# A change to a kernel

A Trainium2 kernel in Tile. Each change is traced through the code before it is run; then its result is given, and at the end why.

## The inputs

From the reference program:

~~~python
kernel_name = 'mk_adj_resnorm_d2_adj_512_70ba11'
def setup_inputs(seed: int = 0):
    np.random.seed(seed)
    _w = jnp.asarray
    def _rec_inputs():
        import jax
        import jax.numpy as jnp
        _gk = jax.random.key(seed)
        x = -0.0005207 + 1.001 * jax.random.normal(jax.random.fold_in(_gk, 1), (64, 256, 512), jnp.float32)
        _a = jax.random.bernoulli(jax.random.fold_in(_gk, 2), 0.0625, (64, 256, 256))
        _a = jnp.logical_or(_a, jnp.eye(256, dtype=bool))
        _af = _a.astype(jnp.float32)
        adj = _af
        _nm = jnp.ones((64, 256), dtype=bool)
        nodemask = _nm
        return x, adj, nodemask
    x, adj, nodemask = _rec_inputs()
    def _L0_gnn_setup():
        import jax, jax.numpy as jnp
        import numpy as np
        N = 4096
        F_IN = 512
        UNITS = 64
        HEADS = 8
        NEG_BIG = -10000000000.0
        key = jax.random.key(seed)
        ks = jax.random.split(key, 7)
        X = jax.random.normal(ks[0], (1, N, F_IN), dtype=jnp.float32)
        A = (jax.random.uniform(ks[1], (1, N, N)) < 0.008).astype(jnp.float32)
        A = jnp.maximum(A, jnp.eye(N, dtype=jnp.float32)[None])
        glorot = lambda k, shp: jax.random.uniform(k, shp, jnp.float32, -1.0, 1.0) * jnp.sqrt(6.0 / (shp[-2] + shp[-1]))
        W = glorot(ks[2], (HEADS, F_IN, UNITS))
        b = jnp.zeros((HEADS, UNITS), dtype=jnp.float32)
        a_self = glorot(ks[3], (HEADS, UNITS, 1))[..., 0]
        a_neigh = glorot(ks[4], (HEADS, UNITS, 1))[..., 0]
        return {'X': X, 'A': A, 'W': W, 'b': b, 'a_self': a_self, 'a_neigh': a_neigh}
    _L0_gnn_all = _L0_gnn_setup()
    _L0_gnn_in = {k: v for k, v in _L0_gnn_all.items() if k in ('W', 'b', 'a_self', 'a_neigh', )}
    del _L0_gnn_all
    def _L1_gnn_setup():
        import jax, jax.numpy as jnp
        import numpy as np
        HEADS = 8
        DIM_HEAD = 64
        LA = 0.33
        LD = 0.33
        LG = 0.33
        key = jax.random.key(seed)
        ks = jax.random.split(key, 6)
        B, N, D = (4, 1024, 512)
        inner = HEADS * DIM_HEAD
        x = jax.random.normal(ks[0], (B, N, D), jnp.float32)
        mask = jax.random.uniform(ks[1], (B, N)) < 0.9
        adjacency_mat = (jax.random.uniform(ks[2], (B, N, N)) < 0.05).astype(jnp.float32)
        distance_mat = jax.random.uniform(ks[3], (B, N, N), jnp.float32) * 5.0
        W_qkv = jax.random.normal(ks[4], (D, inner * 3), jnp.float32) * 0.02
        W_out = jax.random.normal(ks[5], (inner, D), jnp.float32) * 0.02
        b_out = jnp.zeros((D,), jnp.float32)
        return {'x': x, 'mask': mask, 'adjacency_mat': adjacency_mat, 'distance_mat': distance_mat, 'W_qkv': W_qkv, 'W_out': W_out, 'b_out': b_out}
    _L1_gnn_all = _L1_gnn_setup()
    _L1_gnn_in = {k: v for k, v in _L1_gnn_all.items() if k in ('W_qkv', 'W_out', 'b_out', )}
    del _L1_gnn_all
    return {
        "x": x,
        "adj": adj,
        "nodemask": nodemask,
        "L0_gnn_W": _L0_gnn_in["W"],
        "L0_gnn_b": _L0_gnn_in["b"],
        "L0_gnn_a_self": _L0_gnn_in["a_self"],
        "L0_gnn_a_neigh": _L0_gnn_in["a_neigh"],
        "L1_gnn_W_qkv": _L1_gnn_in["W_qkv"],
        "L1_gnn_W_out": _L1_gnn_in["W_out"],
        "L1_gnn_b_out": _L1_gnn_in["b_out"],
    }
~~~

## The kernel

This version passes the check below. Parts that the changes do not touch are left out, as marked.

~~~python
from contextlib import ExitStack
import concourse.bass as bass
import concourse.tile as tile
from concourse import mybir
from concourse.masks import make_identity
from concourse._compat import with_exitstack
FT = mybir.dt.float32
BF = mybir.dt.bfloat16
U8 = mybir.dt.uint8
AF = mybir.ActivationFunctionType
ALU = mybir.AluOpType
AX = mybir.AxisListType
@with_exitstack
def kernel_body(
    ctx: ExitStack,
    tc: tile.TileContext,
    x: bass.AP,
    adj: bass.AP,
    nodemask: bass.AP,
    w0: bass.AP,
    b0: bass.AP,
    a_self: bass.AP,
# ... lines 23 to 27 left out
):
    nc = tc.nc
    P = 128
    NB, N, F = x.shape
    H, _, U = w0.shape
    T = N // P
    C = F // P
    HG = H // 2
    UA = U + 1
    UX = U + 2
    W = 6
    R = W * (H - 1) + 1
    NEG = 1e10
    HIDE = 2.0**100
    TINY = 1e-30
    LA = 0.33
    L_BOTH = 0.33
    EPS = 1e-5
    consts = ctx.enter_context(tc.tile_pool(name="consts", bufs=1))
    io = ctx.enter_context(tc.tile_pool(name="io", bufs=3))
    work = ctx.enter_context(tc.tile_pool(name="work", bufs=2))
    small = ctx.enter_context(tc.tile_pool(name="small", bufs=4))
    dram = ctx.enter_context(
        tc.tile_pool(name="dram", bufs=3, space=bass.MemoryType.DRAM)
    )
    psum = ctx.enter_context(
        tc.tile_pool(name="psum", bufs=2, space=bass.MemoryType.PSUM)
    )
    def ps_tile(shape, name):
        return psum.tile(shape, FT, tag="mm", name=name, bufs=4)
    matmul = nc.tensor.matmul
    def halved(dst, lhsT, rhs, **flags):
        for r in range(2):
            cols = slice(r * (P // 2), (r + 1) * (P // 2))
            matmul(dst[cols], lhsT[:, cols], rhs, **flags)
    def transpose(dst, src):
        nc.tensor.transpose(dst, src, ident[: src.shape[0], : src.shape[0]])
    traced, last = set(), {}
    def in_order():
        new = []
        for ins in reversed(nc.cur_bb.bb.instructions):
            if ins.name in traced:
                break
            traced.add(ins.name)
            new.append(ins)
        for ins in reversed(new):
            if ins.engine in last:
                tc.add_manual_dep(
                    ins,
                    last[ins.engine],
                    mybir.DependencyInfo(
                        mybir.DependencyClass.NoSync, mybir.DependencyReason.DATA
                    ),
                    reason="order of the source",
                )
            last[ins.engine] = ins.name
    C2, F2 = C // 2, F // 2
    X, XB, ADJB, MROW = {}, {}, {}, {}
    B = 32
    Q = P // B
    def load_blocks(dst, src):
        for q in range(Q):
            nc.sync.dma_start(
                dst[q * B : (q + 1) * B],
                src.rearrange("(k r) (c q s) -> q r c k s", r=B, q=Q, s=B)[q],
            )
    def transpose_blocks(dst, src):
        nc.vector.transpose(
            dst.rearrange("p c n -> p (c n)"), src.rearrange("p c k s -> p (c k s)")
        )
    def load(b):
        XB[b] = io.tile([P, C, N // B, B], FT, tag="xb", name=f"xb_{b}", bufs=1)
        load_blocks(XB[b], x[b])
    def load_adj(b):
        ADJB[b] = io.tile([P, T, N // B, B], FT, tag="adj", name=f"adj_{b}", bufs=1)
        load_blocks(ADJB[b], adj[b])
        MROW[b] = io.tile([P, N], U8, tag="mask", name=f"mask_{b}", bufs=4)
        nc.sync.dma_start(MROW[b], nodemask[b].partition_broadcast(P))
    def load_rows(b):
        X[b] = io.tile([P, T, F], FT, tag="hb", name=f"x_{b}", bufs=1)
        nc.sync.dma_start(X[b], x[b].rearrange("(t p) f -> p t f", p=P))
    wo_sb = consts.tile([P, 7, C2, F2], FT, name="wo_sb")
# ... lines 110 to 112 left out
    X[0] = io.tile([P, T, F], FT, tag="hb", name="x_0", bufs=1)
    for t in range(T):
        nc.sync.dma_start(X[0][:, t, :], x[0, t * P : (t + 1) * P, :])
    wf_sb = consts.tile([P, 7, C2, HG, UX], FT, name="wf_sb")
    wf12 = work.tile([P, C2, HG, UX], FT, tag="p", name="wf12", bufs=5)
    wf = [[wf_sb[:, 0], wf12], [wf_sb[:, 1], wf_sb[:, 2]]]
    def load_wf(engine, g):
        for c in range(C):
            engine.dma_start(
                wf[c // C2][g][:, c % C2, :, :U],
                w0[g * HG : (g + 1) * HG, c * P : (c + 1) * P, :].rearrange("h p u -> p h u"),
            )
    load_wf(nc.scalar, 0)
    load_wf(nc.sync, 1)
    mask_sb = io.tile([NB, N], U8, tag="mask", name="mask_sb", bufs=4)
    nc.sync.dma_start(mask_sb, nodemask)
    sel = work.tile([H, H + 1, P], FT, tag="rb", name="sel", bufs=1)
    nc.vector.memset(sel[:, H, :], 1.0)
    rowmask = consts.tile([P, NB // B, N // B, B], FT, name="rowmask")
    load_adj(0)
    b0_bc = consts.tile([P, H, UX], FT, name="b0_bc")
    nc.vector.memset(b0_bc, 0.0)
    nc.sync.dma_start(
        b0_bc[:, :, :U], b0.rearrange("h u -> (h u)").partition_broadcast(P)
    )
    wqk_sb = consts.tile([P, 7, C2, F], FT, name="wqk_sb")
    wv_sb = consts.tile([P, 7, C2, F2], FT, name="wv_sb")
    bo_bc = consts.tile([P, F], FT, name="bo_bc")
    ident = consts.tile([P, P], FT, name="ident")
# ... lines 142 to 145 left out
    eps = consts.tile([P, 1], FT, name="eps")
    nc.vector.memset(eps, EPS)
    neg = consts.tile([P, 1], FT, name="neg")
    nc.vector.memset(neg, -NEG)
    ones = consts.tile([P, P // 4], FT, name="ones")
    nc.vector.memset(ones, 1.0 / LA)
    mhalf = consts.tile([P, T], FT, name="mhalf")
    nc.vector.memset(mhalf, -0.5)
    maskz = io.tile([NB, N], FT, tag="y", name="maskz", bufs=1)
    hide = consts.tile([P, T, NB], FT, name="hide")
    m33 = consts.tile([P, T, NB], FT, name="m33")
    MASK = {}
    def masks(step):
        if step == 0:
            maskf = work.tile([NB, N], FT, tag="adjT", name="maskf", bufs=1)
            nc.vector.tensor_copy(maskf, mask_sb)
            nc.vector.transpose(maskz, maskf)
            pm = MASK["pm"] = psum.tile([P, T, NB], FT, tag="sc", name="pm", bufs=2)
            for t in range(T):
                transpose(pm[:, t, :], maskf[:, t * P : (t + 1) * P])
        else:
            pm = MASK.pop("pm")
            nc.vector.tensor_scalar(hide, pm, -1.0, HIDE, op0=ALU.add, op1=ALU.mult)
            nc.vector.tensor_scalar_mul(m33, pm, L_BOTH)
        in_order()
    def right_factors(w, w12, steps=range(4)):
        w11, w21, w22, m1, m2, m3, m4 = (w[:, i] for i in range(7))
        for i in steps:
            if i == 0:
                nc.vector.tensor_add(m3, w22, w12)
            elif i == 1:
                nc.vector.tensor_sub(m2, m3, w11)
            elif i == 2:
                nc.vector.tensor_sub(m1, w11, w12)
            else:
                nc.vector.tensor_sub(m4, w21, m2)
        in_order()
    def load_rowmask():
        for g in range(NB // B):
            for k in range(Q):
                nc.sync.dma_start(
                    rowmask[k * B : (k + 1) * B, g].rearrange("p i b -> p (i b)"),
                    maskz[g * B : (g + 1) * B, :],
                )
    def load_wo():
        wo12 = work.tile([P, C2, F2], FT, tag="pT", name="wo12", bufs=4)
        parts = w_out.rearrange("(k c p) (g f) -> k g p c f", k=2, p=P, g=2)
        for dst, k, g in ((wo_sb[:, 0], 0, 0), (wo12, 0, 1), (wo_sb[:, 1], 1, 0), (wo_sb[:, 2], 1, 1)):
            nc.sync.dma_start(dst, parts[k, g])
        return wo12
    def load_weights1():
        wk1 = work.tile([P, C2, F], FT, tag="p", name="wk1", bufs=5)
        wv12 = work.tile([P, C2, F2], FT, tag="both", name="wv12", bufs=4)
        parts = w_qkv.rearrange("(k c p) (h s u) -> s k c p h u", k=2, p=P, s=3, u=U)
        def get(dst, s, k, heads=slice(0, H)):
            for c in range(C2):
                nc.sync.dma_start(
                    dst[:, c].rearrange("p (h u) -> p h u", u=U), parts[s, k, c][:, heads]
                )
        get(wqk_sb[:, 0], 0, 0)
        get(wqk_sb[:, 1], 0, 1)
        get(wk1, 1, 0)
        get(wqk_sb[:, 6], 1, 1)
        get(wv_sb[:, 0], 2, 0, slice(0, HG))
        get(wv12, 2, 0, slice(HG, H))
        get(wv_sb[:, 1], 2, 1, slice(0, HG))
        get(wv_sb[:, 2], 2, 1, slice(HG, H))
        def combine(part):
            q1, q2, s1, s2, s3, s4, k2 = (wqk_sb[:, i] for i in range(7))
            if part == 0:
                nc.vector.tensor_add(s1, wk1, k2)
            elif part == 4:
                nc.vector.tensor_sub(s2, s1, q1)
            elif part == 1:
                nc.vector.tensor_sub(s3, q1, wk1)
            elif part == 2:
                nc.vector.tensor_sub(s4, q2, s2)
            else:
                right_factors(wv_sb, wv12)
                return
            in_order()
        return combine
    k1, k2 = slice(0, C2), slice(C2, C)
    n1, n2 = slice(0, P), slice(P, N)
    def left_factors(sums, hT, which=(0, 2, 1, 3)):
        t1, t2, t3, t4 = (sums[:, i] for i in range(4))
        for i in which:
            if i == 0:
                nc.vector.tensor_sub(t1, hT[:, k1, n2], hT[:, k1, n1])
            elif i == 1:
                nc.vector.tensor_sub(t2, hT[:, k2, n2], t1)
            elif i == 2:
                nc.vector.tensor_sub(t3, hT[:, k2, n2], hT[:, k1, n2])
            else:
                nc.vector.tensor_sub(t4, hT[:, k2, n1], t2)
    BANK = dict(p1="chain", p6="chain", p7="chain", p4="chain", p2="alone", p5="pair", p3="pair")
    FIRST = ("p1", "p2", "p5")
    COPIES = dict(p1=11, p6=12, p7=22, p4=21)
    ADDED = {11: "alone", 22: "pair", 12: "pair"}
    def seven(name, shape, matmuls, out):
        banks = {}
        def product(p):
# ... lines 248 to 260 left out
            if p in COPIES:
                nc.scalar.copy(out[COPIES[p]], dst)
        def add(i):
            nc.vector.tensor_add(out[i], banks[ADDED[i]], out[i])
        return product, add
# ... lines 266 to 282 left out
    class LayerNorm:
        def __init__(self, src, b, what):
            self.src = src
            self.sums, self.nmean, self.rstd, self.shift = (
                small.tile([P, T], FT, tag=name, name=f"{name}_{what}_{b}")
                for name in ("sums", "nmean", "rstd", "shift")
            )
        def mean(self, ts=slice(0, T)):
            nc.gpsimd.tensor_scalar_mul(self.nmean[:, ts], self.sums[:, ts], -1.0 / F)
        def squares(self, ts=slice(0, T), whole=None):
            for t in range(ts.start, ts.stop):
                junk = small.tile([P, F], BF, tag="junk", name="junk", bufs=1)
# ... lines 295 to 309 left out
            nc.gpsimd.tensor_mul(self.shift[:, ts], self.nmean[:, ts], rstd)
        def apply(self, ts=slice(0, T)):
            for t in range(ts.start, ts.stop):
                nc.scalar.activation(
                    self.src[:, t, :],
                    self.src[:, t, :],
                    AF.Identity,
                    bias=self.shift[:, t : t + 1],
                    scale=self.rstd[:, t : t + 1],
                )
    V0, GB, CCOL, AT, CT = {}, {}, {}, {}, {}
    WA = {}
    def attention_vectors(g):
        if g == 0:
            WA["psum"] = psum.tile([P, 2, 2, HG, U], FT, tag="sc", name="pa_bc", bufs=2)
            WA["sbuf"] = io.tile([P, 2, 2, HG, U], FT, tag="x1", name="a_bc", bufs=1)
        for k in range(2):
            cols = slice(g * HG * U, (g + 1) * HG * U)
            matmul(
                WA["psum"][:, k, g].rearrange("p h u -> p (h u)"),
                sel[0:1, H, :],
                arow[:, k, cols],
                start=True,
                stop=True,
            )
        nc.scalar.copy(WA["sbuf"][:, :, g], WA["psum"][:, :, g])
        in_order()
    def logit_weights(g, c, step):
        w = wf[c // C2][g][:, c % C2]
        on_pool = c % 2 or (g and c)
        if step == 0:
            prod = WA[g, c] = work.tile(
                [P, 2, HG, U], FT, tag="pT", name=f"prod_{g}_{c}", bufs=4
            )
            engine, src = (nc.gpsimd, "sbuf") if on_pool else (nc.vector, "psum")
            engine.tensor_mul(
                prod, w[:, :, :U].unsqueeze(1).to_broadcast([P, 2, HG, U]), WA[src][:, :, g]
            )
        else:
            nc.vector.tensor_reduce(
                w[:, :, U:].rearrange("p h s -> p s h"), WA.pop((g, c)), AX.X, ALU.add
            )
        in_order()
    XT, XC = {}, {}
    def turned(b):
        def transposes():
            XT[b] = work.tile([P, C, N], FT, tag="xT", name=f"xT_{b}")
            transpose_blocks(XT[b], XB[b])
        def sums():
            XC[b] = work.tile([P, 4, C2, P], FT, tag="xC", name=f"xC_{b}", bufs=1)
            left_factors(XC[b], XT[b])
        return dict(xT=transposes, xC=sums)
    def proj0(b):
        if b == 0:
            XT[b] = work.tile([P, C, N], FT, tag="xT", name=f"xT_{b}")
        xT, xC = XT[b], XC.get(b)
        V0[b] = work.tile([P, T, H, UX], FT, tag="v0", name=f"v0_{b}", bufs=1)
        if b > 1:
            gb = work.tile([P, H, N + 1], FT, tag="gb", name=f"gb_{b}", bufs=1)
            GB[b] = [gb[:, h, :N] for h in range(H)]
        CCOL[b] = small.tile([P, T, H], FT, tag="ccol", name=f"ccol_{b}", bufs=2)
        pa = work.tile([P, T, N], FT, tag="adjT", name=f"adjT_{b}", bufs=1)
        FAR = {}
        def far(part=None):
            if part != 1:
                AT[b] = work.tile([P, T, N], FT, tag="at", name=f"at_{b}", bufs=1)
                nc.scalar.activation(AT[b], pa, AF.Exp, bias=neg, scale=NEG)
            if part == 0:
                return
            FAR[0] = work.tile([P, T, N], FT, tag="far", name=f"far_{b}", bufs=1)
            nc.scalar.activation(FAR[0], pa, AF.Exp, scale=-1.0)
            mrow = small.tile([P, N], FT, tag="mf", name=f"mf_{b}", bufs=1)
            nc.scalar.copy(mrow, MROW[b])
            FAR[1] = mrow
        def shared(part=None):
            mrow = FAR[1]
            if part != 1:
                CT[b] = work.tile([P, T, N], FT, tag="ct", name=f"ct_{b}", bufs=3)
                nc.vector.tensor_add(CT[b], pa, FAR[0])
                FAR[2] = work.tile([P, N], FT, tag="far", name=f"even_{b}", bufs=1)
# ... lines 390 to 406 left out
        def from_rows():
            for t in range(T):
                pt = ps_tile([P, C, P], f"pt_{b}_{t}")
                for c in range(C):
                    transpose(pt[:, c, :], X[b][:, t, c * P : (c + 1) * P])
                nc.scalar.copy(xT[:, :, t * P : (t + 1) * P], pt)
        def rows():
# ... lines 414 to 424 left out
            grow = small.tile([R, N + 1], FT, tag="grow", name=f"grow_{b}", bufs=1)
            nb = small.tile([R, 1], FT, tag="nb", name=f"nb_{b}", bufs=2)
# ... lines 427 to 429 left out
        def broadcast(part):
# ... lines 431 to 439 left out
            gs = dram.tile([H, N + 1], FT, tag="gs", name=f"gs_{b}")
            nc.sync.dma_start(gs, grow[0:R:W])
            nc.sync.dma_start(
                gb.rearrange("p h n -> p (h n)"),
                gs.rearrange("h n -> (h n)").partition_broadcast(P),
            )
        ROW = {}
        def maxima(part=None):
            if part == 1:
                ROW["max"] = ps_tile([P, H], f"pn_{b}")
                matmul(ROW["max"], sel[:, H, :], ROW["diag"], start=True, stop=True)
                return
            if b == 0:
                ps = psum.tile([H, 2, N], FT, tag="sc", name=f"pr_{b}", bufs=2)
            else:
                ps = ps_tile([H, 2, N], f"pr_{b}")
            for s in range(2):
                for t in range(T):
                    transpose(ps[:, s, t * P : (t + 1) * P], V0[b][:, t, :, U + s])
            grow = small.tile([H, N + 1], FT, tag="grow", name=f"grow_{b}", bufs=1)
            nb = small.tile([H, 1], FT, tag="nb", name=f"nb_{b}", bufs=2)
            nc.vector.tensor_reduce(grow[:, N : N + 1], ps[:, 1, :], AX.X, ALU.max)
            nc.vector.tensor_scalar_mul(nb, grow[:, N : N + 1], -0.8)
            nc.scalar.activation(grow[:, :N], ps[:, 0, :], AF.Exp, bias=nb, scale=-0.8)
            diag = small.tile([H, H], FT, tag="diag", name=f"diag_{b}", bufs=1)
            nc.vector.tensor_scalar_mul(diag, ident[:H, :H], grow[:, N : N + 1])
            ROW.update(rows=grow, diag=diag)
        def factors(part=None):
            grow = ROW["rows"]
            if part != 1:
                nc.vector.tensor_scalar(
                    grow[:, :N], grow[:, :N], 1.0, TINY, op0=ALU.min, op1=ALU.max
                )
                GB[b] = []
            h = HG if part == 1 else 0
            while h < (HG if part == 0 else H):
                n = 2 if b == 0 and h < HG else HG
                if n == 2:
                    pg = ps_tile([P, n, N], f"pg_{b}_{h}")
                else:
                    pg = psum.tile([P, n, N], FT, tag="sc", name=f"pg_{b}_{h}", bufs=2)
                for k in range(n):
                    matmul(pg[:, k, :], sel[:, h + k, :], grow[:, :N], start=True, stop=True)
                    GB[b].append(pg[:, k, :])
                h += n
        def columns():
            nd = small.tile([P, T, H], FT, tag="nd", name=f"nd_{b}", bufs=2)
            nc.vector.tensor_sub(
                nd,
                V0[b][:, :, :, U + 1],
                (gb[:, :, N] if b > 1 else ROW["max"])
                .unsqueeze(1)
                .to_broadcast([P, T, H]),
            )
            nc.scalar.activation(CCOL[b], nd, AF.Exp, scale=0.8)
            nc.scalar.activation(V0[b][:, :, :, U], nd, AF.Exp, scale=0.2)
        def halves(t, g):
            return V0[b][:, t, g * HG : (g + 1) * HG]
        product, add = None, None
        if b > 1:
# ... lines 500 to 506 left out
            )
        def bias():
            nc.vector.tensor_add(
                V0[b], V0[b], b0_bc.unsqueeze(1).to_broadcast([P, T, H, UX])
            )
        PF = {}
        def features(t, g, c=None):
            if c is None or c == 0:
                PF[t, g] = ps_tile([P, HG, UX], f"pf_{b}_{t}_{g}")
            for c in range(C) if c is None else (c,):
                halved(
                    PF[t, g],
                    xT[:, c, t * P : (t + 1) * P],
                    wf[c // C2][g][:, c % C2],
                    start=(c == 0),
                    stop=(c == C - 1),
                )
        cols = U if b == 0 else UX
        def logits(t, g):
            nc.vector.tensor_copy(halves(t, g)[:, :, U:], PF[t, g][:, :, U:])
        def copied(t, g):
            nc.vector.tensor_add(
                halves(t, g)[:, :, :cols],
                PF.pop((t, g))[:, :, :cols],
                b0_bc[:, g * HG : (g + 1) * HG, :cols],
            )
        def scaled(h):
            for t in range(T):
                nc.scalar.activation(
                    V0[b][:, t, h, :U],
                    V0[b][:, t, h, :U],
                    AF.Copy,
                    scale=V0[b][:, t, h, U : U + 1],
                )
        return dict(
            copied=copied,
            logits=logits,
            maxima=maxima,
            factors=factors,
            product=product,
            add=add,
            bias=bias,
            xT_rows=from_rows,
            aT=lambda: transpose_blocks(pa, ADJB[b]),
            rows=rows,
            broadcast=broadcast,
# ... lines 553 to 558 left out
    X1, NORM = {}, {}
    def attend0(b):
        pT = {}
        def weights(h):
            tag = "pT" if h < HG else "both" if b > 1 or h > HG + 1 else "p"
            if (b, h) == (0, H - 1):
                pT[h] = work.tile([P, T, N], FT, tag="rec1", name=f"pT_{b}_{h}", bufs=1)
            else:
                pT[h] = work.tile(
# ... lines 568 to 578 left out
        AV = {}
        def product(g, t):
            if t == 0:
                AV[g] = psum.tile([P, T, F], FT, tag="sc", name=f"av0_{b}_{g}", bufs=2)
# ... lines 583 to 597 left out
        def rec0(g):
            REC0[g] = small.tile([P, T, HG], FT, tag="rec", name=f"rec0_{b}_{g}")
            av = AV[g][:, :, : HG * UA].rearrange("p t (h u) -> p t h u", u=UA)
            nc.vector.reciprocal(REC0[g], av[:, :, :, U])
        def norm0(g, t):
            if b not in X1:
                X1[b] = io.tile([P, T, F], FT, tag="x1", name=f"x1_{b}", bufs=1)
            av = AV[g][:, t, : HG * UA].rearrange("p (h u) -> p h u", u=UA)
            if b < 1:
                rec = small.tile([P, HG], FT, tag="rec", name=f"rec0_{b}_{g}_{t}")
                nc.vector.reciprocal(rec, av[:, :, U])
                s = slice(g * HG * U, (g + 1) * HG * U)
                nc.vector.tensor_mul(
                    X1[b][:, t, s].rearrange("p (h u) -> p h u", u=U),
                    av[:, :, :U],
                    rec.unsqueeze(2).to_broadcast([P, HG, U]),
                )
                return
            for k in range(HG):
                h = g * HG + k
                nc.scalar.activation(
                    X1[b][:, t, h * U : (h + 1) * U],
                    av[:, k, :U],
                    AF.Copy,
                    scale=REC0[g][:, t, k : k + 1],
                )
        def end(ts=slice(0, T)):
            if ts.start == 0:
                NORM["l0", b] = LayerNorm(X1[b], b, "l0")
# ... lines 627 to 650 left out
    def proj1(b):
        hT = work.tile([P, C, N], FT, tag="xT", name=f"hT_{b}")
        hC = work.tile([P, 4, C2, P], FT, tag="hC", name=f"hC_{b}", bufs=1)
        QK[b] = work.tile([P, HG, 2, N], FT, tag="qk", name=f"qk_{b}", bufs=1)
        V1[b] = work.tile([P, T, H, U], FT, tag="v1", name=f"v1_{b}")
        if b > 1:
            hb = io.tile([P, C, N // B, B], FT, tag="hb", name=f"hb_{b}", bufs=1)
        HS[b] = dram.tile([N, F], FT, tag="hs", name=f"hs_{b}", bufs=4)
# ... lines 659 to 668 left out
        qk, qk_add = seven(
            f"pq_{b}",
            [P, HG, P],
            lambda p, d: [
                (d[:, g, :], wqk_sb[:, left[p], c, g * P : (g + 1) * P], right[p][:, c])
                for g in range(HG)
# ... lines 675 to 696 left out
        def rows_to_blocks():
            nc.sync.dma_start(HS[b].rearrange("(t p) f -> p t f", p=P), X1[b])
            if b > 1:
                load_blocks(hb, HS[b])
        def transposes():
            transpose_blocks(hT, hb)
        PT = {}
        def from_rows(t):
            ph = ps_tile([P, C, P], f"ph_{b}_{t}")
            for c in range(C):
                transpose(ph[:, c, :], X1[b][:, t, c * P : (c + 1) * P])
            nc.scalar.copy(hT[:, :, t * P : (t + 1) * P], ph)
# ... lines 709 to 718 left out
    PROBS, REC = {}, {}
    def softmax1(b):
        PROBS[b] = [
            work.tile([P, 2, T, N], FT, tag="p", name=f"p_{b}_{g}", bufs=5)
# ... lines 723 to 725 left out
        PZ = {}
        def scores(g, part=None):
# ... lines 728 to 732 left out
            else:
                pz = psum.tile([P, 2, T, N], FT, tag="sc", name=f"pz_{b}_{g}", bufs=2)
# ... lines 735 to 763 left out
        def pairs(g):
            p = PROBS[b][g]
            both[g] = work.tile([P, 2, N], FT, tag="both", name=f"both_{b}_{g}", bufs=4)
            nc.vector.scalar_tensor_tensor(
                both[g], p[:, :, 0, :], TINY, p[:, :, 1, :], op0=ALU.add, op1=ALU.add
            )
        def sums(pd, g):
            for r in range(2):
                k = 2 * (g % 2) + r
                matmul(
                    pd[k * 32 : (k + 1) * 32, g // 2, :],
                    ones,
                    both[g][:, r, :],
                    start=True,
                    stop=True,
                    tile_position=(0, 32 * k),
                )
        PD = {}
        def row_sums():
            pd = ps_tile([P, 2, N], f"pd_{b}")
            for g in range(HG):
                sums(pd, g)
            PD[0] = pd
        def invert(step=None):
            K = 2 * N // B
            if step in (None, 0):
                zd = PD["blocks"] = work.tile([P, K, B], FT, tag="far", name=f"zd_{b}", bufs=1)
# ... lines 791 to 794 left out
            if step in (None, 1):
                inv = PD["inv"] = small.tile([P, K], FT, tag="inv", name=f"inv_{b}", bufs=2)
# ... lines 797 to 806 left out
        def inverted():
            zd = PD["blocks"]
            rec = work.tile([P, 2, N], FT, tag="rec1", name=f"rec1_{b}", bufs=1)
# ... lines 810 to 815 left out
            REC[b] = work.tile([P, 4, 2, N], FT, tag="rb", name=f"rb_{b}", bufs=1)
            rs = dram.tile([4, 2, N], FT, tag="rs", name=f"rs_{b}")
# ... lines 818 to 823 left out
    Y, WO = {}, {}
    def attend1(b):
        if b < NB - 1:
            oT = work.tile([P, C, N], FT, tag="oT", name=f"oT_{b}", bufs=1)
        else:
            oT = work.tile([P, C, N], FT, tag="xC", name=f"oT_{b}", bufs=1)
        av = {}
        def weights(g, step=None):
            p, k = PROBS[b][g], 2 * (g % 2)
            if step != 1:
# ... lines 834 to 859 left out
        def rows_again():
            tag = "y" if b < NB - 2 else "hb"
            Y[b] = io.tile([P, T, F], FT, tag=tag, name=f"y_{b}", bufs=1)
            nc.sync.dma_start(Y[b], HS[b].rearrange("(t p) f -> p t f", p=P))
        def sum_up(po, t):
# ... lines 865 to 875 left out
            if b == NB - 1:
                NORM["l1", b].mean(slice(t, t + 1))
        def squares(*ts):
            if b < NB - 1 and not (ts and ts[0].start):
                NORM["l1", b].mean()
            NORM["l1", b].squares(*ts)
        SEVEN = {}
        def half_blocks(part):
# ... lines 884 to 886 left out
            SEVEN["sums"] = oC = work.tile([P, 4, C2, P], FT, tag="xC", name=f"oC_{b}", bufs=1)
            left_factors(oC, oT, (0, 2, 1))
            SEVEN["o"] = o = io.tile([P, T, F], FT, tag="xb", name=f"o_{b}", bufs=1)
# ... lines 890 to 901 left out
        LAST = {}
        def last_values():
            raw = psum.tile([P, HG, N], FT, tag="sc", name="raw", bufs=2)
# ... lines 905 to 916 left out
            common = psum.tile([P, HG, N], FT, tag="sc", name="common", bufs=2)
# ... lines 918 to 927 left out
            sel = work.tile([P, Q, U], FT, tag="gb", name="heads", bufs=1)
# ... lines 929 to 946 left out
        def residual():
            if b == NB - 1:
                Y[b] = X1[b]
            nc.vector.tensor_add(
                Y[b], Y[b], bo_bc.unsqueeze(1).to_broadcast([P, T, F])
            )
        def project(t):
# ... lines 954 to 964 left out
            sum_up(po, t)
        def store(ts=None):
            if ts is not None:
                NORM["l1", b].apply(ts)
                nc.sync.dma_start(
                    out[b].rearrange("(t p) f -> p t f", p=P)[:, ts], Y[b][:, ts]
                )
                return
            NORM.pop(("l1", b)).apply()
            nc.sync.dma_start(out[b].rearrange("(t p) f -> p t f", p=P), Y[b])
# ... lines 975 to 992 left out
    S = {}
    def do(stage, b, step, *args):
        if 0 <= b < NB:
            if (stage, b) not in S:
                S[stage, b] = stages[stage](b)
            S[stage, b][step](*args)
            in_order()
    def start():
        tiles = [slice(t, t + 1) for t in range(T)]
        attention_vectors(0)
        logit_weights(0, 0, 0)
        logit_weights(0, 1, 0)
        logit_weights(0, 0, 1)
        logit_weights(0, 2, 0)
        attention_vectors(1)
        logit_weights(0, 3, 0)
        do("proj0", 0, "xT_rows")
        logit_weights(0, 1, 1)
        logit_weights(0, 2, 1)
        masks(0)
        logit_weights(0, 3, 1)
        logit_weights(1, 1, 0)
        logit_weights(1, 0, 0)
        logit_weights(1, 0, 1)
        masks(1)
        for g in range(2):
            for c in range(C):
                if g == 1 and c:
                    if c > 1:
                        logit_weights(1, c, 0)
                    logit_weights(1, c, 1)
                for t in range(T):
                    do("proj0", 0, "features", t, g, c)
        for g in range(2):
            for t in range(T):
                do("proj0", 0, "logits", t, g)
        do("proj0", 0, "aT")
        do("proj0", 0, "far", 0)
        load_adj(1)
        do("proj0", 0, "maxima")
        do("proj0", 0, "copied", 0, 0)
        do("proj0", 0, "maxima", 1)
        do("proj0", 0, "factors", 0)
        do("proj0", 0, "columns")
        do("proj0", 0, "copied", 1, 0)
        do("proj0", 0, "factors", 1)
        for h in range(HG):
            do("proj0", 0, "scaled", h)
            do("attend0", 0, "weights", h)
        do("proj0", 0, "far", 1)
        for t in range(T):
            do("attend0", 0, "product", 0, t)
        do("turned", 1, "xT")
        load(2)
        do("proj0", 0, "copied", 0, 1)
        do("proj0", 0, "copied", 1, 1)
        for h in range(HG, H):
            do("proj0", 0, "scaled", h)
            do("attend0", 0, "weights", h)
        for t in range(T):
            do("proj0", 1, "features", t, 0)
        for t in range(T):
            do("attend0", 0, "product", 1, t)
        for t in range(T):
            do("proj0", 1, "features", t, 1)
        for t in range(T):
            for g in range(2):
                do("attend0", 0, "norm0", g, t)
            do("attend0", 0, "end", tiles[t])
            do("attend0", 0, "squares", tiles[t])
        do("attend0", 0, "norm", tiles[0])
        do("attend0", 0, "norm", tiles[1])
        do("proj0", 1, "copied", 0, 0)
        do("proj0", 1, "copied", 1, 0)
        do("proj0", 0, "shared", 0)
        do("proj0", 1, "copied", 0, 1)
        do("proj0", 1, "aT")
        do("proj0", 1, "copied", 1, 1)
        do("proj0", 1, "maxima")
# ... lines 1072 to 1075 left out
        do("proj0", 1, "maxima", 1)
        do("proj0", 1, "columns")
        do("proj1", 0, "qk", "p1")
        do("proj0", 1, "factors", 0)
        do("proj0", 0, "shared", 1)
        do("proj0", 1, "far")
        load_adj(2)
        combine_weights1(0)
        combine_weights1(4)
        do("proj1", 0, "qk", "p2")
        do("proj1", 0, "hC")
        do("proj1", 0, "qk_add", 11)
        do("proj1", 0, "qk", "p6")
        combine_weights1(1)
        for h in range(HG):
            do("proj0", 1, "scaled", h)
            do("attend0", 1, "weights", h)
        do("proj1", 0, "qk", "p5")
        do("proj1", 0, "qk", "p7")
        do("proj0", 1, "factors", 1)
        for h in range(HG, H):
            do("proj0", 1, "scaled", h)
        combine_weights1(2)
        do("proj1", 0, "qk_add", 22)
        for h in range(HG, H):
            do("attend0", 1, "weights", h)
        do("proj1", 0, "qk", "p4")
        do("proj1", 0, "qk", "p3")
        do("proj1", 0, "qk_add", 12)
        combine_weights1(3)
    def second_beside_first():
        b = 1
# ... lines 1108 to 1302 left out
    def end():
# ... lines 1304 to 1309 left out
        WO["12"] = work.tile([P, C2, F2], FT, tag="pT", name="wo12_again", bufs=4)
# ... lines 1311 to 1363 left out
        do("attend1", b - 1, "store")
        tiles = [slice(t, t + 1) for t in range(T)]
        for t in range(T):
            do("attend1", b, "project", t)
            do("attend1", b, "squares", tiles[t])
        for t in range(T):
            do("attend1", b, "store", tiles[t])
    in_order()
    load(1)
    combine_weights1 = load_weights1()
    start()
    second_beside_first()
    for b in range(2, NB):
        attention0_beside_projections1(b)
        attention1_beside_projections0(b)
    end()
_INS = [
    "x",
# ... lines 1382 to 1391 left out
def kernel(**inputs):
# ... lines 1393 to 1399 left out
    for name in _INS:
# ... lines 1401 to 1404 left out
        args.append(
            nc.dram_tensor(
# ... lines 1407 to 1412 left out
    args.append(
        nc.dram_tensor(
# ... lines 1415 to 1422 left out
~~~

## The check

Each version is built for the chip and then run in the instruction-level simulator with its race detector on. The run must end, and the outputs must be finite and agree with the reference within bounds. A version can fail by a data race, a semaphore race, a deadlock, NaN or inf, wrong values, a read of memory that it has not written, or a refusal by the build. The simulator fills memory that was never written with NaN and refuses most reads of bytes that still belong to an earlier tile. Tile gives a tile its slot at its first write; tiles of one tag take their slots in the order in which the code first writes them, while other ready work may be reordered; a deadlock over slots is found when the kernel is built.

## Change 1, to the kernel above

~~~diff
--- before.py
+++ after.py
@@ -123,9 +123,9 @@
                 w0[g * HG : (g + 1) * HG, c * P : (c + 1) * P, :].rearrange("h p u -> p h u"),
             )
     load_wf(nc.scalar, 0)
-    load_wf(nc.sync, 1)
     mask_sb = io.tile([NB, N], U8, tag="mask", name="mask_sb", bufs=4)
     nc.sync.dma_start(mask_sb, nodemask)
+    load_wf(nc.sync, 1)
     sel = work.tile([H, H + 1, P], FT, tag="rb", name="sel", bufs=1)
     nc.vector.memset(sel[:, H, :], 1.0)
     rowmask = consts.tile([P, NB // B, N // B, B], FT, name="rowmask")
@@ -157,16 +157,16 @@
     MASK = {}
     def masks(step):
         if step == 0:
-            maskf = work.tile([NB, N], FT, tag="adjT", name="maskf", bufs=1)
-            nc.vector.tensor_copy(maskf, mask_sb)
+            maskf = work.tile([NB, N], FT, tag="far", name="maskf", bufs=1)
+            nc.scalar.copy(maskf, mask_sb)
             nc.vector.transpose(maskz, maskf)
-            pm = MASK["pm"] = psum.tile([P, T, NB], FT, tag="sc", name="pm", bufs=2)
+            pm = MASK["pm"] = ps_tile([P, T, NB], "pm")
             for t in range(T):
                 transpose(pm[:, t, :], maskf[:, t * P : (t + 1) * P])
         else:
             pm = MASK.pop("pm")
-            nc.vector.tensor_scalar(hide, pm, -1.0, HIDE, op0=ALU.add, op1=ALU.mult)
-            nc.vector.tensor_scalar_mul(m33, pm, L_BOTH)
+            nc.scalar.activation(hide, pm, AF.Copy, bias=-HIDE, scale=HIDE)
+            nc.scalar.mul(m33, pm, L_BOTH)
         in_order()
     def right_factors(w, w12, steps=range(4)):
         w11, w21, w22, m1, m2, m3, m4 = (w[:, i] for i in range(7))
@@ -323,32 +323,42 @@
         if g == 0:
             WA["psum"] = psum.tile([P, 2, 2, HG, U], FT, tag="sc", name="pa_bc", bufs=2)
             WA["sbuf"] = io.tile([P, 2, 2, HG, U], FT, tag="x1", name="a_bc", bufs=1)
+            WA["columns"] = work.tile([P, C, 2, B], FT, tag="hC", name="wa", bufs=1)
+            nc.vector.memset(WA["columns"], 0.0)
         for k in range(2):
             cols = slice(g * HG * U, (g + 1) * HG * U)
             matmul(
-                WA["psum"][:, k, g].rearrange("p h u -> p (h u)"),
+                WA["psum"][:, g, k].rearrange("p h u -> p (h u)"),
                 sel[0:1, H, :],
                 arow[:, k, cols],
                 start=True,
                 stop=True,
             )
-        nc.scalar.copy(WA["sbuf"][:, :, g], WA["psum"][:, :, g])
+        nc.scalar.copy(WA["sbuf"][:, g], WA["psum"][:, g])
         in_order()
     def logit_weights(g, c, step):
-        w = wf[c // C2][g][:, c % C2]
-        on_pool = c % 2 or (g and c)
         if step == 0:
             prod = WA[g, c] = work.tile(
                 [P, 2, HG, U], FT, tag="pT", name=f"prod_{g}_{c}", bufs=4
             )
-            engine, src = (nc.gpsimd, "sbuf") if on_pool else (nc.vector, "psum")
+            engine, src = (nc.gpsimd, "sbuf") if c % 2 or g and c else (nc.vector, "psum")
             engine.tensor_mul(
-                prod, w[:, :, :U].unsqueeze(1).to_broadcast([P, 2, HG, U]), WA[src][:, :, g]
+                prod,
+                wf[c // C2][g][:, c % C2, :, :U].unsqueeze(1).to_broadcast([P, 2, HG, U]),
+                WA[src][:, g],
             )
         else:
             nc.vector.tensor_reduce(
-                w[:, :, U:].rearrange("p h s -> p s h"), WA.pop((g, c)), AX.X, ALU.add
-            )
+                WA["columns"][:, c, :, g * HG : (g + 1) * HG], WA.pop((g, c)), AX.X, ALU.add
+            )
+        in_order()
+    def vectors_placed():
+        for k in range(2):
+            for g in range(2):
+                nc.scalar.copy(
+                    wf[k][g][:, :, :, U:].rearrange("p c h s -> p c s h"),
+                    WA["columns"][:, k * C2 : (k + 1) * C2, :, g * HG : (g + 1) * HG],
+                )
         in_order()
     XT, XC = {}, {}
     def turned(b):
@@ -444,23 +454,39 @@
                 gs.rearrange("h n -> (h n)").partition_broadcast(P),
             )
         ROW = {}
+        def logits():
+            pl = ps_tile([P, 2, N], f"pl_{b}")
+            for c in range(C):
+                matmul(
+                    pl[: B + H, 0],
+                    WA["columns"][:, c].rearrange("p s k -> p (s k)")[:, : B + H],
+                    xT[:, c],
+                    start=(c == 0),
+                    stop=(c == C - 1),
+                )
+            near = pl[:, 1, : T * H].rearrange("p (t h) -> p t h", h=H)
+            for t in range(T):
+                for c in range(C):
+                    matmul(
+                        near[:, t],
+                        xT[:, c, t * P : (t + 1) * P],
+                        WA["columns"][:, c, 1, :H],
+                        start=(c == 0),
+                        stop=(c == C - 1),
+                    )
+            ROW.update(logits=pl, near=near, max=pl[:, 1, T * H : (T + 1) * H])
         def maxima(part=None):
             if part == 1:
-                ROW["max"] = ps_tile([P, H], f"pn_{b}")
+                nd = ROW["nd"] = small.tile([P, T, H], FT, tag="nd", name=f"nd_{b}", bufs=2)
+                nc.vector.tensor_copy(nd, ROW["near"])
                 matmul(ROW["max"], sel[:, H, :], ROW["diag"], start=True, stop=True)
                 return
-            if b == 0:
-                ps = psum.tile([H, 2, N], FT, tag="sc", name=f"pr_{b}", bufs=2)
-            else:
-                ps = ps_tile([H, 2, N], f"pr_{b}")
-            for s in range(2):
-                for t in range(T):
-                    transpose(ps[:, s, t * P : (t + 1) * P], V0[b][:, t, :, U + s])
+            pl = ROW["logits"]
             grow = small.tile([H, N + 1], FT, tag="grow", name=f"grow_{b}", bufs=1)
             nb = small.tile([H, 1], FT, tag="nb", name=f"nb_{b}", bufs=2)
-            nc.vector.tensor_reduce(grow[:, N : N + 1], ps[:, 1, :], AX.X, ALU.max)
+            nc.vector.tensor_reduce(grow[:, N : N + 1], pl[B : B + H, 0], AX.X, ALU.max)
             nc.vector.tensor_scalar_mul(nb, grow[:, N : N + 1], -0.8)
-            nc.scalar.activation(grow[:, :N], ps[:, 0, :], AF.Exp, bias=nb, scale=-0.8)
+            nc.scalar.activation(grow[:, :N], pl[:H, 0], AF.Exp, bias=nb, scale=-0.8)
             diag = small.tile([H, H], FT, tag="diag", name=f"diag_{b}", bufs=1)
             nc.vector.tensor_scalar_mul(diag, ident[:H, :H], grow[:, N : N + 1])
             ROW.update(rows=grow, diag=diag)
@@ -471,22 +497,21 @@
                     grow[:, :N], grow[:, :N], 1.0, TINY, op0=ALU.min, op1=ALU.max
                 )
                 GB[b] = []
-            h = HG if part == 1 else 0
-            while h < (HG if part == 0 else H):
-                n = 2 if b == 0 and h < HG else HG
-                if n == 2:
-                    pg = ps_tile([P, n, N], f"pg_{b}_{h}")
-                else:
-                    pg = psum.tile([P, n, N], FT, tag="sc", name=f"pg_{b}_{h}", bufs=2)
-                for k in range(n):
-                    matmul(pg[:, k, :], sel[:, h + k, :], grow[:, :N], start=True, stop=True)
+            for g in range(2) if part is None else (part,):
+                pg = psum.tile([P, HG, N], FT, tag="sc", name=f"pg_{b}_{g}", bufs=2)
+                for k in range(HG):
+                    matmul(
+                        pg[:, k, :], sel[:, g * HG + k, :], grow[:, :N], start=True, stop=True
+                    )
                     GB[b].append(pg[:, k, :])
-                h += n
         def columns():
-            nd = small.tile([P, T, H], FT, tag="nd", name=f"nd_{b}", bufs=2)
+            if b > 1:
+                nd = small.tile([P, T, H], FT, tag="nd", name=f"nd_{b}", bufs=2)
+            else:
+                nd = ROW["nd"]
             nc.vector.tensor_sub(
                 nd,
-                V0[b][:, :, :, U + 1],
+                V0[b][:, :, :, U + 1] if b > 1 else nd,
                 (gb[:, :, N] if b > 1 else ROW["max"])
                 .unsqueeze(1)
                 .to_broadcast([P, T, H]),
@@ -512,34 +537,28 @@
         PF = {}
         def features(t, g, c=None):
             if c is None or c == 0:
-                PF[t, g] = ps_tile([P, HG, UX], f"pf_{b}_{t}_{g}")
+                PF[t, g] = ps_tile([P, HG, U], f"pf_{b}_{t}_{g}")
+                halved(
+                    PF[t, g],
+                    sel[0:1, H, :],
+                    b0_bc[0:1, g * HG : (g + 1) * HG, :U],
+                    start=True,
+                    stop=False,
+                )
             for c in range(C) if c is None else (c,):
                 halved(
                     PF[t, g],
                     xT[:, c, t * P : (t + 1) * P],
-                    wf[c // C2][g][:, c % C2],
-                    start=(c == 0),
+                    wf[c // C2][g][:, c % C2, :, :U],
+                    start=False,
                     stop=(c == C - 1),
                 )
-        cols = U if b == 0 else UX
-        def logits(t, g):
-            nc.vector.tensor_copy(halves(t, g)[:, :, U:], PF[t, g][:, :, U:])
-        def copied(t, g):
-            nc.vector.tensor_add(
-                halves(t, g)[:, :, :cols],
-                PF.pop((t, g))[:, :, :cols],
-                b0_bc[:, g * HG : (g + 1) * HG, :cols],
-            )
         def scaled(h):
             for t in range(T):
-                nc.scalar.activation(
-                    V0[b][:, t, h, :U],
-                    V0[b][:, t, h, :U],
-                    AF.Copy,
-                    scale=V0[b][:, t, h, U : U + 1],
-                )
+                v = V0[b][:, t, h]
+                src = v[:, :U] if b > 1 else PF[t, h // HG][:, h % HG]
+                nc.scalar.activation(v[:, :U], src, AF.Copy, scale=v[:, U : U + 1])
         return dict(
-            copied=copied,
             logits=logits,
             maxima=maxima,
             factors=factors,
@@ -603,16 +622,6 @@
             if b not in X1:
                 X1[b] = io.tile([P, T, F], FT, tag="x1", name=f"x1_{b}", bufs=1)
             av = AV[g][:, t, : HG * UA].rearrange("p (h u) -> p h u", u=UA)
-            if b < 1:
-                rec = small.tile([P, HG], FT, tag="rec", name=f"rec0_{b}_{g}_{t}")
-                nc.vector.reciprocal(rec, av[:, :, U])
-                s = slice(g * HG * U, (g + 1) * HG * U)
-                nc.vector.tensor_mul(
-                    X1[b][:, t, s].rearrange("p (h u) -> p h u", u=U),
-                    av[:, :, :U],
-                    rec.unsqueeze(2).to_broadcast([P, HG, U]),
-                )
-                return
             for k in range(HG):
                 h = g * HG + k
                 nc.scalar.activation(
@@ -1000,42 +1009,47 @@
     def start():
         tiles = [slice(t, t + 1) for t in range(T)]
         attention_vectors(0)
-        logit_weights(0, 0, 0)
-        logit_weights(0, 1, 0)
-        logit_weights(0, 0, 1)
-        logit_weights(0, 2, 0)
         attention_vectors(1)
-        logit_weights(0, 3, 0)
+        for step in (
+            (0, 0, 0),
+            (0, 1, 0),
+            (0, 3, 0),
+            (0, 0, 1),
+            (0, 2, 0),
+            (0, 1, 1),
+            (0, 2, 1),
+            (0, 3, 1),
+            (1, 1, 0),
+            (1, 2, 0),
+            (1, 0, 0),
+            (1, 0, 1),
+            (1, 1, 1),
+            (1, 3, 0),
+            (1, 2, 1),
+            (1, 3, 1),
+        ):
+            logit_weights(*step)
         do("proj0", 0, "xT_rows")
-        logit_weights(0, 1, 1)
-        logit_weights(0, 2, 1)
+        for c in range(C):
+            for t in range(T):
+                do("proj0", 0, "features", t, 0, c)
         masks(0)
-        logit_weights(0, 3, 1)
-        logit_weights(1, 1, 0)
-        logit_weights(1, 0, 0)
-        logit_weights(1, 0, 1)
         masks(1)
-        for g in range(2):
-            for c in range(C):
-                if g == 1 and c:
-                    if c > 1:
-                        logit_weights(1, c, 0)
-                    logit_weights(1, c, 1)
-                for t in range(T):
-                    do("proj0", 0, "features", t, g, c)
-        for g in range(2):
-            for t in range(T):
-                do("proj0", 0, "logits", t, g)
+        do("proj0", 0, "logits")
+        for c in range(2):
+            do("proj0", 0, "features", 0, 1, c)
+        do("proj0", 0, "maxima")
         do("proj0", 0, "aT")
         do("proj0", 0, "far", 0)
         load_adj(1)
-        do("proj0", 0, "maxima")
-        do("proj0", 0, "copied", 0, 0)
+        combine_weights1 = load_weights1()
         do("proj0", 0, "maxima", 1)
+        for c in range(2, C):
+            do("proj0", 0, "features", 0, 1, c)
+        do("proj0", 0, "columns")
         do("proj0", 0, "factors", 0)
-        do("proj0", 0, "columns")
-        do("proj0", 0, "copied", 1, 0)
         do("proj0", 0, "factors", 1)
+        do("proj0", 0, "features", 1, 1)
         for h in range(HG):
             do("proj0", 0, "scaled", h)
             do("attend0", 0, "weights", h)
@@ -1044,42 +1058,48 @@
             do("attend0", 0, "product", 0, t)
         do("turned", 1, "xT")
         load(2)
-        do("proj0", 0, "copied", 0, 1)
-        do("proj0", 0, "copied", 1, 1)
+        do("attend0", 0, "rec0", 0)
         for h in range(HG, H):
             do("proj0", 0, "scaled", h)
-            do("attend0", 0, "weights", h)
+        do("attend0", 0, "norm0", 0, 0)
+        do("attend0", 0, "norm0", 0, 1)
+        do("attend0", 0, "weights", HG)
+        do("attend0", 0, "weights", HG + 1)
+        do("proj0", 1, "logits")
+        vectors_placed()
+        do("proj0", 1, "maxima")
+        do("attend0", 0, "weights", HG + 2)
+        do("attend0", 0, "weights", HG + 3)
         for t in range(T):
             do("proj0", 1, "features", t, 0)
+        do("proj0", 1, "maxima", 1)
         for t in range(T):
             do("attend0", 0, "product", 1, t)
+        do("proj0", 1, "columns")
+        do("proj0", 0, "shared", 0)
+        do("proj0", 1, "aT")
+        do("proj0", 1, "far", 0)
+        do("proj0", 1, "factors", 0)
+        do("attend0", 0, "rec0", 1)
+        for t in range(T):
+            do("attend0", 0, "norm0", 1, t)
+            do("attend0", 0, "end", tiles[t])
+        do("attend0", 0, "squares", tiles[0])
+        do("attend0", 0, "squares", tiles[1])
         for t in range(T):
             do("proj0", 1, "features", t, 1)
-        for t in range(T):
-            for g in range(2):
-                do("attend0", 0, "norm0", g, t)
-            do("attend0", 0, "end", tiles[t])
-            do("attend0", 0, "squares", tiles[t])
+        do("proj0", 1, "factors", 1)
+        for h in range(HG):
+            do("proj0", 1, "scaled", h)
         do("attend0", 0, "norm", tiles[0])
         do("attend0", 0, "norm", tiles[1])
-        do("proj0", 1, "copied", 0, 0)
-        do("proj0", 1, "copied", 1, 0)
-        do("proj0", 0, "shared", 0)
-        do("proj0", 1, "copied", 0, 1)
-        do("proj0", 1, "aT")
-        do("proj0", 1, "copied", 1, 1)
-        do("proj0", 1, "maxima")
         do("proj1", 0, "from_rows", 0)
         do("proj1", 0, "from_rows", 1)
         do("proj1", 0, "blocks")
         load_rows(1)
-        do("proj0", 1, "maxima", 1)
-        do("proj0", 1, "columns")
+        for h in range(HG):
+            do("attend0", 1, "weights", h)
         do("proj1", 0, "qk", "p1")
-        do("proj0", 1, "factors", 0)
-        do("proj0", 0, "shared", 1)
-        do("proj0", 1, "far")
-        load_adj(2)
         combine_weights1(0)
         combine_weights1(4)
         do("proj1", 0, "qk", "p2")
@@ -1087,18 +1107,16 @@
         do("proj1", 0, "qk_add", 11)
         do("proj1", 0, "qk", "p6")
         combine_weights1(1)
-        for h in range(HG):
+        do("proj0", 0, "shared", 1)
+        do("proj0", 1, "far", 1)
+        load_adj(2)
+        do("proj1", 0, "qk", "p5")
+        do("proj1", 0, "qk", "p7")
+        for h in range(HG, H):
             do("proj0", 1, "scaled", h)
             do("attend0", 1, "weights", h)
-        do("proj1", 0, "qk", "p5")
-        do("proj1", 0, "qk", "p7")
-        do("proj0", 1, "factors", 1)
-        for h in range(HG, H):
-            do("proj0", 1, "scaled", h)
         combine_weights1(2)
         do("proj1", 0, "qk_add", 22)
-        for h in range(HG, H):
-            do("attend0", 1, "weights", h)
         do("proj1", 0, "qk", "p4")
         do("proj1", 0, "qk", "p3")
         do("proj1", 0, "qk_add", 12)
@@ -1370,7 +1388,6 @@
             do("attend1", b, "store", tiles[t])
     in_order()
     load(1)
-    combine_weights1 = load_weights1()
     start()
     second_beside_first()
     for b in range(2, NB):
~~~

### Trace

1. Hunks in order.
- `load_wf(nc.sync, 1)` moves behind the `mask_sb` DMA.
- `masks`: `maskf` goes from tag `adjT` to `far`, `pm` from `sc` to `mm`; three vector operations become scalar ones.
- `attention_vectors`: the layout becomes `[g, k]`; new `WA["columns"]` [128, 4, 2, 32], tag `hC`.
- `logit_weights` reduces into the columns; `vectors_placed` copies them into `wf[...U:]`.
- New `logits`: one `mm` bank `pl` holds row logits, `near` and `max`.
- `maxima` and `columns` read `pl` and `nd`; `factors` writes two `sc` tiles.
- `features` seeds the bias by a K=1 matmul; `copied` is gone; `scaled` reads PSUM.
- `norm0` loses its b<1 branch.
- `start` is reordered; `load_weights1()` moves into it.

2. Does `maskf` in `far` meet another tile? Its readers are the vector transpose and two PE transposes in `masks(0)`. The next `far` tile is written in `far(1)` of b=0, much later. `hide`: `scale=HIDE, bias=-HIDE` on mask 1 gives 2^100-2^100=0, on mask 0 gives -2^100, as `(pm-1)*HIDE` did. PSUM in, SBUF out is legal on ScalarE.

3. `WA["psum"]` is 2*2*4*64*4 = 4096 B, two banks. With `[:, g, k]`, g=0 fills bank 0 with k=0 and k=1. Each is a complete single-matmul group, so the second `start=True` clears bits but no data. The copy `[:, g]` and the product operand `WA[src][:, g]` both have shape [128, 2, 4, 64].

4. Can the `prod` slots (tag `pT`, 4) lock? Written: 00, 01, 03; reduce 00; 02. That is at most four. Reduces 01, 02 and 03 follow, then 11, 12, 10; reduces 10, 11; then 13; reduces 12, 13. Vector order is p00, r00, p02, r01, r02, r03, p10, r10, r11, r12, r13; Pool order is 01, 03, 11, 12, 13. No wait points forward.

5. Who writes the columns before `logits` reads `[: B + H]`, 40 of 64? The memset to 0.0 covers all; the reduce writes `[:, c, :, g*4:(g+1)*4]`, [128, 2, 4], matching its output. Column 0..7 is s=0, 32..39 is s=1. All 8 reduces precede `logits(0)`. Output partitions 32..39 are s=1, which `pl[B : B + H, 0]` takes for the maximum; `pl[:H, 0]` is s=0, as before. The PSUM start at 32 and SBUF start at 0 are both quadrant starts.

6. Do the groups inside `pl` destroy each other? `pl` is 2*256*4 = 2048 B, one bank. Group A (columns 0..255, partitions 0..39) runs c=0..3 to its stop. Then `near[:, 0]` (columns 256..263) clears the bank's bits and runs to its stop, then `near[:, 1]` (264..271), and last `max` (272..279). No two are open together. The PSUM page states that `first_mm` clears bits, not data, so the finished sums stay. The reads of `pl` and the later `max` matmul are the same tile, so Tile orders them by bank.

7. `columns`: `tensor_sub(nd, nd, max)` has one PSUM tensor input. The Trainium skill's PSUM page says a second one would read as zeros; the `tensor_copy(nd, ROW["near"])` closes this, and it comes before the sub. `V0[...U]` is then written by Exp. `V0[...U+1]` is unwritten for b<2; the attention product's width is `HG * UA` with UA=U+1, and `bias`, which takes all UX, goes with the b>1 products.

8. `features`: lhsT `sel[0:1, H, :]` is [1, 64] per half, rhs [1, 4, 64]. Half 0 clears quadrants 0-1, half 1 quadrants 2-3, then c=0..3 accumulate with `start=False`. Each PF tile has a bank to itself, so for t=0, g=1 the `maxima` matmul between c=1 and c=2 does not touch its bits. `sel` is ones by its memset, `b0_bc` by DMA. The PE finishes matmuls in program order, so seed and sums keep their order.

9. Slots of `mm` (4), b=0: pt, pt released; PF00, PF10, pm, pl; PF01 needs pm, released by scalar `masks(1)`. Live: PF00, PF10, pl, PF01. PF11 needs `pl`, last read by `columns`, issued earlier. b=1: `pl_1` takes a slot freed by `scaled` 0..3; PF00 and PF10 follow. `scaled` 4..7 precede them on ScalarE. After `columns` frees `pl_1`, PF01 and PF11 make four. `scaled` 0..3 come before `from_rows`, freeing two. During `qk`, PF01 and PF11 are live beside chain and alone; `qk_add 11` precedes `p5`, so chain and pair also fit. The bank allocation in `seven` is left out; one bank each is what [128, 4, 128] fp32 gives.

10. Slots of `sc` (2): pa_bc, pg_0_0, pg_0_1, av0_0_0 (after weights 0..3), av0_0_1 (after weights 4..7), pg_1_0 (after `norm0` g=0, issued earlier), pg_1_1 (after `norm0` g=1, issued earlier). No wait points forward.

11. V0 has bufs=1. Is V0[1] written before V0[0] is finished? Its first write is now `columns(1)`, after `product(1, t)` of b=0. `logits(1)` and `maxima(1)` do not touch V0. `grow_1` and `diag_1` come after `factors(0)` and `maxima(0, 1)`.

12. `hC` bufs=1: the columns' last readers are `logits(1)` and `vectors_placed`; `hC_0` is first written by `do("proj1", 0, "hC")` later. `vectors_placed` shapes are [128, 2, 2, 4] on both sides, and the indices `wf[k][g]` with chunks 2k..2k+1 agree with `c // C2`. Features read only `:U`.

13. `far(1, 0)` now precedes `shared(0, 1)`, and tag `at` has one slot. Would `shared(0, 1)` read AT[0]? Its rest is left out; the printed part uses `pa`, FAR and CT. The other known readers, weights of b=0, are all earlier. The `adjT` slot: `shared(0, 0)` precedes `aT(1)`. `far`/`mf` slots: `shared(0, 1)` precedes `far(1, 1)`.

14. `p` (5): wf12, wk1, pT0_4, pT0_5, pT1_4; pT1_5 takes a slot freed by product 1. `both` (4): wv12, pT0_6, pT1_6, pT1_7. `combine_weights1` is local to `start` now; parts 0, 4, 1, 2, 3 are all called there after the assignment. On the sync queue its loads follow `load_adj(1)`, which waits for `aT(0)`.

15. `norm0` for b=0 needs REC0: `rec0, 0` precedes `norm0, 0, t`, and `rec0, 1` precedes `norm0, 1, t`. `end` and `squares` follow both halves of X1. `a_bc` in tag `x1` is finished with product 13.

16. No fault follows from the printed lines. The riskiest new access is the shared bank `pl`; the finished-group order in `logits` and the copy of `near` before the `max` matmul close it. What is left is the unseen rest of `shared` and `seven`. The forecast is a pass.

Verdict before the run: it passes the check (chance of passing: 80 in 100).

### Result

The version passed the check.

## Why change 1 passed

A near version deadlocked:

~~~text
DeadlockException: Deadlock detected!
Tile v0_1_384 (needed by I-439, InstTensorCopy from kernel.py::480) is waiting for a slot of tag 'v0' of pool 'work' (bufs=1); all of that tag's slots are held by v0_0_163.
If the tiles on a line above must be live at the same time, raise bufs= for their tag or give some of them another tag.
  line 1431, in kernel: with _tile.TileContext(nc) as tc:
~~~

From that version to this one:

~~~diff
--- before.py
+++ after.py
@@ -478,5 +478,6 @@
         def maxima(part=None):
             if part == 1:
-                nc.vector.tensor_copy(V0[b][:, :, :, U + 1], ROW["near"])
+                nd = ROW["nd"] = small.tile([P, T, H], FT, tag="nd", name=f"nd_{b}", bufs=2)
+                nc.vector.tensor_copy(nd, ROW["near"])
                 matmul(ROW["max"], sel[:, H, :], ROW["diag"], start=True, stop=True)
                 return
@@ -505,8 +506,11 @@
                     GB[b].append(pg[:, k, :])
         def columns():
-            nd = small.tile([P, T, H], FT, tag="nd", name=f"nd_{b}", bufs=2)
+            if b > 1:
+                nd = small.tile([P, T, H], FT, tag="nd", name=f"nd_{b}", bufs=2)
+            else:
+                nd = ROW["nd"]
             nc.vector.tensor_sub(
                 nd,
-                V0[b][:, :, :, U + 1],
+                V0[b][:, :, :, U + 1] if b > 1 else nd,
                 (gb[:, :, N] if b > 1 else ROW["max"])
                 .unsqueeze(1)
~~~

The kernel holds because `v0_1` is not written until batch 0 is done with `v0_0`. `V0[b]` comes from tag `v0` with `bufs=1`, and a tile takes its slot at its first write.

In the near version, `maxima(1)` of batch 1 wrote `V0[b][:, :, :, U + 1]` with `tensor_copy`. The message names that write: `v0_1_384`, needed by I-439, an `InstTensorCopy`, while `v0_0_163` holds the slot. `start` issues `do("proj0", 1, "maxima", 1)` before `do("attend0", 0, "product", 1, t)`, and that product still has to read batch 0's features.

The rest of the cycle is likely, as the message prints only the slot. The matmul into `ROW["max"]` follows the copy and writes the same `pl` bank that the copy reads through `ROW["near"]`. Tile therefore makes it wait for the copy. `in_order()` keeps the products behind that matmul on TensorE. The copy waits for the products, and they wait for the copy.

Now the copy lands in `nd`, tag `nd` with `bufs=2`, so `nd_1` has a free slot beside `nd_0`. The first write of `v0_1` moves to the Exp in `columns()`, called after the products. The deciding rule, a slot at first write, comes from the statement of the check; the held slot comes from the message.

The trace in hindsight. The forecast was right. Step 11 decided it: it asks whether `V0[1]` is written too early, and answers with `columns(1)` after `product(1, t)`, exactly what the near version violated. Step 7 sees the copy into `nd` only as the cure for two PSUM inputs; it does not mention that its destination matters, though step 11 covers that.



Step 16 ranks the shared bank `pl` as riskiest. That bank is probably one edge of the near version's cycle, but the slot of `v0` is the other and goes unnamed there. Steps 7, 9 and 13 rest partly on left-out lines: the b>1 products, the bank allocation in `seven`, and the rest of `shared`. The pass settles their doubts for the simulator and the slot doubts for the build; nothing was run on a chip.

To carry over. When batches are overlapped and a tag has one buffer, find the new batch's first write of that tag, even a small column copy, and check that every reader of the old tile is issued earlier and that none is queued behind work which waits for that write.
